# A change to a kernel

A Trainium2 kernel in raw Bass. Each change is traced through the code before it is run; then its result is given, and at the end why.

## The inputs

The reference program's inputs, by name, type and shape:

~~~text
L0_attn_x: float32 [1, 8192, 512]
L0_attn_in_proj_w: float32 [2, 2048, 512]
L0_attn_conv_w: float32 [2, 1024, 1, 4]
L0_attn_conv_b: float32 [2, 1024]
L0_attn_x_proj_w: float32 [2, 64, 1024]
L0_attn_dt_proj_w: float32 [2, 1024, 32]
L0_attn_dt_proj_b: float32 [2, 1024]
L0_attn_A_log: float32 [2, 1024, 16]
L0_attn_D: float32 [2, 1024]
L0_attn_out_proj_w: float32 [2, 512, 1024]
L0_ffn_ln_gamma: float32 [512]
L0_ffn_ln_beta: float32 [512]
L0_ffn_mu: float32 [512, 16, 16]
L0_ffn_scale: float32 [1]
L0_ffn_w1: float32 [16, 512, 128]
L0_ffn_b1: float32 [16, 128]
L0_ffn_w2: float32 [16, 128, 512]
L0_ffn_b2: float32 [16, 512]
~~~

## The kernel

This version passes the check below. Parts that the changes do not touch are left out, as marked.

~~~python
from contextlib import ExitStack
import concourse.bass as bass
from concourse import mybir
ALU = mybir.AluOpType
ACT = mybir.ActivationFunctionType
AX_X = mybir.AxisListType.X
F32 = mybir.dt.float32
P = 128
D_MODEL = 512
D_INNER = 1024
STATES = 16
TAPS = 4
RANK = 32
SEQ = 8192
LAYERS = 2
T = 512
J = T // P
NC = SEQ // T
KD = D_MODEL // P
NB = D_INNER // P
HB = NB // 2
GROUPS = 2 * STATES
SCANS = GROUPS * HB
XD = RANK + 2 * STATES
PAR = STATES + TAPS + 3
LN_EPS = 1e-5
NORM_EPS = 1e-12
EXPERTS = 16
# ... lines 29 to 44 stand in the diff
def timetable():
    at, end_of = 0.0, {}
    work, take = [[] for _ in range(SLOTS_BODY)], [[] for _ in range(2 * SLOTS_BODY)]
    w_at = [[] for _ in range(2 * PAIRS)]
    for i, (kind, x, earliest) in enumerate(ORDER):
        at = max(at, earliest)
        if kind == "conv":
            at = max(at, end_of["conv_half", x] + CONV_LAG)
        if kind == "x_proj":
            at = max(at, end_of["conv", NB - 1] + X_PROJ_LAG)
        if kind in ("turn_c", "delta_next"):
            at = max(at, end_of["x_proj", 0] + XDBL_LAG)
        slots = [int(at + q / RATE) for q in range(PRODUCTS[kind])]
        at += PRODUCTS[kind] / RATE
        for slot in sorted(set(slots)):
            lo = slots.index(slot)
            work[slot].append((kind, x, i, lo, lo + slots.count(slot)))
        end = end_of[kind, x] = slots[-1]
        if kind == "conv_half":
            take[end + TAKE_LAG - TAPS_LEAD].append(("taps", x, i))
        take[end + TAKE_LAG].append((kind, x, i))
        if kind.startswith("delta") and x % 2 == 1:
            for q, part in enumerate(("exp", "ln")):
                take[end + TAKE_LAG + 1 + q].append((part + kind[5:], x // 2, i))
            for q, part in enumerate(("sum", "product")):
                w_at[(end + W_LAG) // 2 + q].append((part + kind[5:], x // 2))
        if kind == "conv" and x % HB == HB - 1:
            take[end + TAKE_LAG].append(("silu_u", x // HB, i))
        if kind == "gate" and x % HB == HB - 1:
            take[end + TAKE_LAG].append(("silu_z", x // HB, i))
    return work, take, w_at, end_of
WORK, TAKE, W_AT, END_OF = timetable()
def tiles(first, last):
    kept = [i for i, (kind, _, _) in enumerate(ORDER) if not (first and kind in NOT_FIRST or last and kind in NOT_LAST)]
# ... lines 79 to 105 stand in the diff
        self.index = {t: i for i, t in enumerate(self.order)}
        self.by_dve, self.by_act, dve, act = {}, {}, 0, 0
        for t in self.order:
            self.by_dve[t], self.by_act[t] = dve, act
            if by_act(t):
                act += 1
# ... lines 112 to 123 stand in the diff
        self.layer = layer
        self.first, self.last = at_start and layer == 0, at_end and layer == LAYERS - 1
        self.enters, self.leaves = at_start and layer > 0, at_end and layer < LAYERS - 1
        self.layer_before = layer - self.enters
# ... lines 128 to 133 stand in the diff
    for layer in range(LAYERS):
        start, end = layer * NC, layer * NC + NC - 1
        run(start, Kind(layer, at_start=True))
        with eng.Fori(start + 1, end) as G:
            run(G, Kind(layer))
        run(end, Kind(layer, at_end=True))
def proj_base(G, kind):
    return PROJ_PROLOGUE if kind.first else G * PROJ_TILES + (PROJ_PROLOGUE + PROJ_FIRST - PROJ_TILES)
def turn_base(G, kind):
# ... lines 143 to 148 stand in the diff
    def ps(name, shape):
        return ctx.enter_context(nc.psum_tensor(name, shape, F32))
    def sem(name):
        return ctx.enter_context(nc.semaphore(name))
    w_in = sb("w_in", [P, KD, 2 * D_INNER])
    w_out = sb("w_out", [P, NB, D_MODEL])
    w_x = sb("w_x", [P, NB, XD])
    w_dt = sb("w_dt", [XD + 1, D_INNER])
    par = sb("par", [P, PAR, NB])
    neg_a = sb("neg_a", [P, STATES, NB])
    conv_diag = sb("conv_diag", [P, 2, TAPS, P])
    d_diag = sb("d_diag", [P, NB, P])
    ident = sb("ident_m", [P, P])
    zeros = sb("zeros_m", [P, NB * 3])
# ... lines 163 to 165 left out
    halo = sb("halo", [P, NB, 3])
    u = sb("u", [P, NB, T])
    delta = sb("delta", [P, NB, T])
    w = sb("w", [P, NB, T])
    zy = sb("zy", [P, NB, T])
    xdbl = sb("xdbl", [P, T])
    c_next = sb("c_next", [P, J, STATES])
    c_now = sb("c_now", [P, J, STATES])
    b_rep = sb("b_rep", [P, 4, T])
# ... lines 175 to 181 stand in the diff
    decay = ps("decay", [P, HB, T])
    turn = ps("turn", [P, TURNS, T])
    proj = ps("proj", [P, RING, T])
    conv_weights_in = sem("conv_weights_in")
    xproj_weights_in = sem("xproj_weights_in")
    delta_weights_in = sem("delta_weights_in")
    a_weights_in = sem("a_weights_in")
# ... lines 189 to 201 left out
    proj_done = sem("proj_done")
# ... lines 203 to 205 left out
    c_set = sem("c_set")
# ... lines 207 to 215 left out
    turn_full = sem("turn_full")
    x_done = sem("x_done")
    v_done = sem("v_done")
    vsum_set = sem("vsum_set")
    hlast_set = sem("hlast_set")
    block = ctx.enter_context(nc.Block())
    G_END = LAYERS * NC
    @block.sync
    def _(sp):
        sp.sem_inc(b_stored, 16)
        conv_par, dt_par, d_par = slice(STATES, STATES + TAPS + 1), slice(PAR - 2, PAR - 1), slice(PAR - 1, PAR)
# ... lines 227 to 231 left out
        def load_a(l):
            sp.dma_start(par[:, 0:STATES, :], d["par"][l, :, 0:STATES, :]).then_inc(a_weights_in, 16)
# ... lines 234 to 244 left out
        def load_x(dst, G, layer, done):
            if layer > 0:
                sp.wait_ge(out_stored, (G - NC + 1) * (KD * 16) + 16)
            sp.dma_start(dst[:], d["xt"][bass.ds(G, 1)].rearrange("a p k t -> (a p) k t")).then_inc(done, 16)
        def load_conv(X, layer):
            sp.wait_ge(convin_set, X * NB + C_XC)
            load_x(x_conv, X, layer, xconv_in)
        def load_b(G, k):
            sp.wait_ge(bu_set, G * PAIRS + (2 * (k - 4) + 2 + C_BU))
            if k == 0:
                sp.wait_ge(b_stored, G * 16 + 32)
            src = d["b_rows"][bass.ds(G, 1), k % STATES, :].rearrange("a t -> (a t)").partition_broadcast(P)
            sp.dma_start(b_rep[:, k % 4, :], src).then_inc(brep_in[k % 4], 16)
        def body(G, kind, before_last=False):
            new = kind.layer + 1
            next_but_one = kind.layer_next if not before_last else new
            for k in range(GROUPS):
# ... lines 262 to 273 left out
                if k == 25 and next_but_one < LAYERS and not kind.last:
                    load_conv(G + 2, next_but_one)
                if k == 27 and before_last and new < LAYERS:
# ... lines 277 to 281 left out
                if k == GROUPS - 1 and kind.enters:
# ... lines 283 to 294 left out
        for layer in range(LAYERS):
            start, end = layer * NC, layer * NC + NC - 1
            body(start, Kind(layer, at_start=True))
            with sp.Fori(start + 1, end - 1) as G:
                body(G, Kind(layer))
            body(end - 1, Kind(layer), before_last=True)
            body(end, Kind(layer, at_end=True))
        sp.wait_ge(out_stored, 16 + LAYERS * NC * KD * 16)
    @block.tensor
    def _(pe):
        pe.wait_ge(ident_set, 2)
        def parts(out, operands, part, count):
            for n in range(*part):
                lhs, rhs = operands(n)
                mm = pe.matmul(out[0:lhs.shape[1], :], lhs, rhs, start=n == 0, stop=n == count - 1)
            if part[1] == count:
                mm.then_inc(proj_full, 1)
        def conv_half(out, X, layer, b, part):
            if b == 0 and part[0] == 0:
                pe.wait_ge(conv_weights_in, layer * 32 + 32)
                pe.wait_ge(xconv_in, X * 16 + 16)
            parts(out, lambda k: (w_in[:, k, b * P:(b + 1) * P], x_conv[:, k, :]), part, KD)
        def conv(out, X, b, part):
            if part[0] == 0:
                pe.wait_ge(convin_set, X * NB + (b + 1 + C_XC))
            parts(out, lambda k: (conv_diag[:, b % 2, k, :], conv_in[:, b % 2, k:k + T]), part, TAPS)
        def x_proj(out, X, layer, part):
            if part[0] == 0:
                pe.wait_ge(xproj_weights_in, layer * 16 + 16)
                pe.wait_ge(u_set, X * 2 + 2)
            parts(out, lambda b: (w_x[:, b, :], u[:, b, :]), part, NB)
        def gate(out, G, layer, b, part):
            if b == 0 and part[0] == 0:
                pe.wait_ge(gate_weights_in, layer * 16 + 16)
                pe.wait_ge(xgate_in, G * 16 + 16)
            parts(out, lambda k: (w_in[:, k, D_INNER + b * P:D_INNER + (b + 1) * P], x_gate[:, k, :]), part, KD)
        def out_proj(out, ydone, layer, o, part):
            if o == 0 and part[0] == 0:
                pe.wait_ge(out_weights_in, layer * 16 + 16)
                pe.wait_ge(x_done, ydone)
            parts(out, lambda b: (w_out[:, b, o * P:(o + 1) * P], zy[:, b, :]), part, NB)
        def turn_c(out, X):
            pe.wait_ge(xdbl_set, X + 1)
            for j in range(J):
                mm = pe.transpose(out[:, j * P:(j + 1) * P], xdbl[:, j * P:(j + 1) * P], ident[:])
            mm.then_inc(proj_full, 1)
        def delta_proj(out, X, layer, b):
            pe.wait_ge(delta_weights_in, layer * 32 + 32)
            pe.wait_ge(xdbl_set, X + 1)
            pe.matmul(out, w_dt[:, b * P:(b + 1) * P], xdbl[0:XD + 1, :], start=True, stop=True).then_inc(proj_full, 1)
        def bank(G, kind, i):
# ... lines 346 to 362 stand in the diff
            for b in range(HB):
                mm = pe.transpose(out[:, b * P:(b + 1) * P], h[:, k % 2, b, j * P:(j + 1) * P], ident[:])
            mm.then_inc(turn_full, 1)
        def skip(out, G, layer, hf, j):
            pe.wait_ge(dd_set, layer + 1)
            pe.wait_ge(u_set, G * 2 + (hf + 1))
            for b in range(HB):
# ... lines 370 to 377 stand in the diff
        def turn_tile(G, kind, tile):
            what, x, j = tile
            out = turn_bank(G, kind, tile)
            if what == "skip":
                skip(out, G, kind.layer, x, j)
# ... lines 383 to 390 stand in the diff
            return proj[:, n % RING, :]
        X, n = 0, 0
        for b in range(0, NB, 2):
            for half in (b, b + 1):
                conv_half(prologue_bank(n), X, 0, half, (0, KD))
                n += 1
            for whole in (b, b + 1):
                conv(prologue_bank(n), X, whole, (0, TAPS))
                n += 1
        x_proj(prologue_bank(n), X, 0, (0, NB))
        n += 1
        turn_c(prologue_bank(n), X)
# ... lines 403 to 406 left out
        def body(G, kind):
            for s in range(SLOTS_BODY):
                for tile in TURN_AT[s]:
                    if tile in kind.turns.index:
                        turn_tile(G, kind, tile)
                for what, x, i, lo, hi in WORK[s]:
                    if not kind.has(what):
                        continue
                    out = bank(G, kind, i) if lo == 0 else proj[:, kind.place[i] % RING, :]
                    if what == "delta":
                        delta_proj(out, G, kind.layer, x)
                    if what == "delta_next":
                        delta_proj(out, G + 1, kind.layer_next, x)
                    if what == "conv_half":
                        conv_half(out, G + 1, kind.layer_next, x, (lo, hi))
                    if what == "conv":
                        conv(out, G + 1, x, (lo, hi))
                    if what == "out":
                        ydone = dve_base(G, kind) + (kind.turns.by_dve["y", 1, HB - 1] + 1 + C_TURN)
                        out_proj(out, ydone, kind.layer_before, x, (lo, hi))
                    if what == "x_proj":
                        x_proj(out, G + 1, kind.layer_next, (lo, hi))
                    if what == "turn_c":
                        turn_c(out, G + 1)
                    if what == "gate":
                        gate(out, G, kind.layer, x, (lo, hi))
        all_chunks(pe, body)
        end = Kind(LAYERS - 1, over=True)
        for tile in CARRIED:
            turn_tile(G_END, end, tile)
        done = proj_base(G_END - 1, end) + Kind(LAYERS - 1, at_end=True).n_tiles
        for o in range(KD):
            pe.wait_ge(proj_done, done + o + 1 - RING + C_PROJ)
            out_proj(proj[:, o % RING, :], dve_base(G_END, end) + END_TURNS.by_dve["y", 1, HB - 1] + 1 + C_TURN, LAYERS - 1, o, (0, NB))
    @block.scalar
    def _(act):
        act.sem_inc(proj_done, C_PROJ)
# ... lines 444 to 446 left out
        act.sem_inc(v_done, C_PROD)
# ... lines 448 to 452 left out
        def set_a(G, layer):
            act.wait_ge(a_weights_in, layer * 16 + 16)
            if layer > 0:
                act.wait_ge(decay_set, G * SLOTS_BODY)
            act.activation(neg_a[:], par[:, 0:STATES, :], ACT.Exp).then_inc(a_set, 1)
# ... lines 458 to 460 left out
        def clear_halo(layer, freed):
            act.wait_ge(proj_done, freed)
            act.copy(halo[:].rearrange("p b t -> p (b t)"), zeros[:]).then_inc(halo_set, 1)
            act.wait_ge(halo_set, layer + 1)
        def set_d(G, layer):
            act.wait_ge(skip_weights_in, layer * 16 + 16)
            if layer > 0:
                act.wait_ge(turn_full, turn_base(G - 1, Kind(layer - 1)) + ALL_TURNS.index["skip", 1, J - 1] + 1)
            for b in range(NB):
                ins = act.activation(d_diag[:, b, :], ident[:], ACT.Copy, scale=par[:, PAR - 1, b:b + 1])
            ins.then_inc(dd_set, 1)
        conv_bias = STATES + TAPS
        def taps(layer, b):
            if b == 0:
                act.wait_ge(conv_weights_in, layer * 32 + 32)
            for k in range(TAPS):
                act.activation(conv_diag[:, b % 2, k, :], ident[:], ACT.Copy, scale=par[:, STATES + k, b:b + 1])
        def conv_half(src, freed, X, b):
            act.wait_ge(proj_done, freed)
            act.copy(conv_in[:, b % 2, 0:3], halo[:, b, :])
            act.copy(conv_in[:, b % 2, 3:3 + T], src).then_inc(convin_set, 1)
            act.wait_ge(convin_set, X * NB + (b + 1 + C_XC))
            act.copy(halo[:, b, :], src[:, T - 3:T]).then_inc(proj_done, 1)
        def conv(src, X, skipped, b):
            act.wait_ge(w_set, X * NB + (b + 1))
            if skipped is not None:
                act.wait_ge(turn_full, skipped)
            act.activation(u[:, b, :], src, ACT.Identity, bias=par[:, conv_bias, b:b + 1]).then_inc(proj_done, 1)
        def silu_u(freed, hf):
            act.wait_ge(proj_done, freed)
            act.activation(u[:, hf * HB:hf * HB + HB, :], u[:, hf * HB:hf * HB + HB, :], ACT.Silu).then_inc(u_set, 1)
            exp_tables()
        def x_proj(src, X):
            act.wait_ge(b_stored, X * 16 + 16)
            act.copy(xdbl[0:XD, :], src[0:XD, :]).then_inc(xdbl_set, 1)
            act.wait_ge(xdbl_set, X + 1)
            act.dma_start(d["b_rows"][bass.ds(X, 1)].rearrange("a n t -> (a n) t"),
# ... lines 498 to 504 stand in the diff
                act.wait_ge(bu_set, X * PAIRS + (b // HB * (PAIRS // 2) - PAIRS // 2 + C_BU))
            act.activation(w[:, b, :], src, ACT.Abs)
            act.activation(delta[:, b, :], src, ACT.Relu).then_inc(proj_done, 1)
        def softplus_exp(X, freed, pair):
            act.wait_ge(proj_done, freed)
            act.activation(w[:, 2 * pair:2 * pair + 2, :], w[:, 2 * pair:2 * pair + 2, :], ACT.Exp, scale=-1.0).then_inc(exp_set, 1)
# ... lines 511 to 513 left out
        def gate(src, b):
            act.copy(zy[:, b, :], src).then_inc(proj_done, 1)
        def silu_z(freed, hf):
            act.wait_ge(proj_done, freed)
            act.activation(zy[:, hf * HB:hf * HB + HB, :], zy[:, hf * HB:hf * HB + HB, :], ACT.Silu).then_inc(z_set, 1)
            exp_tables()
        def out_proj(src, freed, G, o):
            act.wait_ge(out_stored, G * (KD * 16) + (o * 16 + 16))
            act.copy(stage[:], src).then_inc(proj_done, 1)
            act.wait_ge(proj_done, freed)
            act.dma_start(d["xt"][bass.ds(G + NC, 1), :, o, :].rearrange("a p t -> (a p) t"), stage[:]).then_inc(out_stored, 16)
        def decay_of(G, kind, k, b):
            hf, n = divmod(k, STATES)
            blk, s = hf * HB + b, HB * k + b
            act.wait_ge(scanned, G * SLOTS_BODY + (s + 1 - HB + C_SCAN))
            if n == 0:
# ... lines 530 to 548 stand in the diff
        exp_tables()
        X, n = 0, 0
        clear_halo(0, C_PROJ)
        def first_tile(n):
            act.wait_ge(proj_full, n + 1)
            return proj[:, n % RING, :]
        for b in range(0, NB, 2):
            taps(0, b)
            taps(0, b + 1)
            for half in (b, b + 1):
                conv_half(first_tile(n), n + C_PROJ, X, half)
                n += 1
            for whole in (b, b + 1):
                conv(first_tile(n), X, None, whole)
                n += 1
        for hf in range(2):
            silu_u(n + C_PROJ, hf)
        x_proj(first_tile(n), X)
# ... lines 567 to 572 stand in the diff
        for pair in range(HB // 2):
            softplus_exp(X, n + C_PROJ, pair)
            softplus_ln(X, pair)
        set_a(0, 0)
        set_d(0, 0)
        def take_tiles(G, position, kind, now, behind):
            for what, x, i in TAKE[position]:
                if what.startswith("taps"):
                    if kind.has("conv_half"):
                        taps(kind.layer_next, x)
                    continue
                if not kind.has({"silu_u": "conv", "silu_z": "gate", "exp": "delta", "ln": "delta",
                                 "exp_next": "delta_next", "ln_next": "delta_next"}.get(what, what)):
                    continue
                place = kind.place[i] - (kind.n_tiles if behind else 0)
                full = proj_base(*now) + (place + 1)
                freed = proj_base(*now) + (place + C_PROJ)
                src = proj[:, kind.place[i] % RING, :]
                if what not in ("silu_u", "silu_z", "exp", "ln", "exp_next", "ln_next"):
                    act.wait_ge(proj_full, full)
                if what == "delta":
                    delta_parts(src, G, x)
# ... lines 595 to 598 left out
                if what == "conv_half":
                    conv_half(src, freed, G + 1, x)
                if what == "conv":
                    conv(src, G + 1, turn_base(*now) + (now[1].turns.index["skip", x // HB, J - 1] + 1), x)
                if what == "silu_u":
                    silu_u(freed + 1, x)
                if what == "out":
                    out_proj(src, freed + 1, G - 1, x)
                if what == "x_proj":
                    x_proj(src, G + 1)
                if what == "turn_c":
                    turn_c(src, G + 1)
                if what == "delta_next":
                    delta_parts(src, G + 1, x)
# ... lines 613 to 615 left out
                    softplus_ln(G + 1, x)
                if what == "gate":
                    gate(src, x)
                if what == "silu_z":
                    silu_z(freed + 1, x)
        def body(G, kind):
            if kind.enters:
                set_a(G, kind.layer)
                set_d(G, kind.layer)
            if kind.leaves:
                clear_halo(kind.layer + 1, proj_base(G, kind) + C_PROJ)
            for k in range(GROUPS):
                for b in range(HB):
                    s = HB * k + b
                    decay_of(G, kind, k, b)
                    if b == 0 and k > 1:
# ... lines 632 to 642 stand in the diff
        all_chunks(act, body)
# ... lines 644 to 649 stand in the diff
            out_proj(proj[:, o % RING, :], base + o + 1 + C_PROJ, G_END - 1, o)
    @block.gpsimd
    def _(pool):
        pool.sem_inc(bu_set, C_BU)
        pool.sem_inc(w_set, C_W)
        pool.sem_inc(vsum_set, C_PROD)
        pool.memset(zeros[:], 0.0).then_inc(zeros_set, 1)
# ... lines 657 to 665 left out
        pool.affine_select(out=ident[:], in_=ident[:], compare_op=ALU.not_equal, fill=1.0, base=0,
                           pattern=[[-1, P]], channel_multiplier=1).then_inc(ident_set, 1)
        def sum_delta(X, pair):
            lo = 2 * pair
            pool.wait_ge(softplus_set, X * HB + (pair + 1))
            pool.tensor_tensor(delta[:, lo:lo + 2, :], delta[:, lo:lo + 2, :], w[:, lo:lo + 2, :], ALU.add).then_inc(delta_set, 1)
        def product(X, pair):
            lo = 2 * pair
            pool.wait_ge(delta_set, X * HB + (pair + 1))
            pool.wait_ge(u_set, X * 2 + (pair * 2 // HB + 1))
            pool.tensor_tensor(w[:, lo:lo + 2, :], delta[:, lo:lo + 2, :], u[:, lo:lo + 2, :], ALU.mult).then_inc(w_set, 2)
        def inputs(G, k, pr):
            hf, n = divmod(k, STATES)
            blk, s = hf * HB + 2 * pr, HB * k + 2 * pr
            if pr == 0:
                pool.wait_ge(brep_in[k % 4], G * (GROUPS * 4) + (k // 4 + 1) * 16)
            if n == 0:
                pool.wait_ge(w_set, G * NB + (blk + 2 + C_W))
# ... lines 684 to 695 stand in the diff
        def delta_w(G, what, pair):
            X = G + what.endswith("_next")
            if what.startswith("sum"):
                sum_delta(X, pair)
            else:
                product(X, pair)
        def body(G, kind):
            for p in range(PAIRS):
                for what, pair in W_AT[p]:
                    if kind.has(what.replace("sum", "delta").replace("product", "delta")):
# ... lines 706 to 719 stand in the diff
            dve.wait_ge(decay_set, G * SLOTS_BODY + (s + 1))
# ... lines 721 to 731 stand in the diff
        def add_state(G, kind, k, j):
            tile = "state", k, j
# ... lines 734 to 748 stand in the diff
            i = kind.turns.index[tile]
# ... lines 750 to 779 stand in the diff
    def __init__(self, eng, sem, base):
        self.eng, self.sem, self.base, self.n = eng, sem, base, 0
    def link(self, ins):
        ins.then_inc(self.sem, 1)
        self.n += 1
        self.eng.wait_ge(self.sem, self.base + self.n)
def makers(nc, ctx, tag):
    def sb(name, shape):
        return ctx.enter_context(nc.sbuf_tensor(name + tag, shape, F32))
# ... lines 789 to 793 left out
def build_identity(pool, ident, ident_set):
    pool.memset(ident[:], 0.0).then_inc(ident_set, 1)
    pool.wait_ge(ident_set, 1)
    pool.affine_select(out=ident[:], in_=ident[:], compare_op=ALU.not_equal, fill=1.0, base=0,
# ... lines 798 to 815 left out
def norm_input(nc, ctx, d, rstd, nmr):
    sb, ps, sem = makers(nc, ctx, "_n")
# ... lines 818 to 826 left out
    turn = ps("turn", [P, 2, KD, T])
# ... lines 828 to 834 left out
    def _(pool):
# ... lines 836 to 838 left out
    def _(sp):
# ... lines 840 to 845 left out
    def _(dve):
        dve.sem_inc(coef_set, 2)
        def step(i, s, live):
            if live[1]:
# ... lines 850 to 854 left out
                dve.scalar_tensor_tensor(nmr[:, bass.ds(c * J, J)], mv[:, s1, :, 0], -1.0, now, ALU.mult, ALU.mult).then_inc(coef_set, 1)
# ... lines 856 to 862 left out
    def _(act):
# ... lines 864 to 869 left out
        def step(i, s, live):
            if live[1]:
# ... lines 872 to 874 left out
                for j in range(J):
                    ins = act.activation(xn[:, s1, j, :], x[:, s1, j, :], ACT.Identity, scale=rstd[:, bass.ds(c * J + j, 1)],
# ... lines 877 to 882 left out
            if live[2]:
# ... lines 884 to 886 left out
                act.copy(xt[:, s], turn[:, s]).then_inc(xt_set, 1)
# ... lines 888 to 893 left out
    def _(pe):
# ... lines 895 to 905 left out
def moe_logits(nc, ctx, d, rstd, nmr, logits, run_top):
    sb, ps, sem = makers(nc, ctx, "_l")
# ... lines 908 to 911 left out
    scale = sb("scale", [P, 1])
# ... lines 913 to 948 left out
    def _(pool):
# ... lines 950 to 953 left out
        def step(i, s, live):
            if live[0]:
# ... lines 956 to 958 left out
                pool.tensor_tensor(x1[:, s], r[:, s], x[:, s], ALU.add).then_inc(x1_set, 1)
        pipelined(pool, 2, step)
    @block.sync
    def _(sp):
# ... lines 963 to 965 left out
        sp.dma_start(scale[:], d["scale"].partition_broadcast(P)).then_inc(small_in, 16)
        with sp.Fori(0, NC // 2) as pair:
            for s in range(2):
# ... lines 969 to 972 left out
                sp.dma_start(mt[:], d["xt"][bass.ds(c + LAYERS * NC, 1)].rearrange("a p k t -> (a p) k t")).then_inc(mt_in, 16)
    @block.vector
    def _(dve):
# ... lines 976 to 981 left out
        dve.tensor_tensor(mu_sq[:], mu[:], mu[:], ALU.mult).then_inc(sq_set, 1)
# ... lines 983 to 986 left out
        dve.tensor_tensor(mu[:], mu[:], mu_norm[:].unsqueeze(1).to_broadcast([P, KD, SLOTS]), ALU.mult).then_inc(mu_set, 1)
        def step(i, s, live):
            if live[0]:
                dve.wait_ge(res_set, i + 1)
                dve.wait_ge(x1_set, i + 1)
                for j in range(J):
                    dve.wait_ge(ta_set, i * J + (j + 2))
                    dve.tensor_tensor(r[:, s, j, :], ta[:, j % 2, :], res[:, j, :], ALU.add).then_inc(r_set, 1)
# ... lines 995 to 1004 left out
            if live[0]:
# ... lines 1006 to 1009 left out
                dve.scalar_tensor_tensor(nb1[:], mv[:, :, 0], -1.0, r1[:], ALU.mult, ALU.mult).then_inc(coef_set, 1)
            if live[1]:
# ... lines 1012 to 1015 left out
                dve.tensor_tensor(q[:], q[:], r2[:], ALU.mult).then_inc(q_set, 1)
# ... lines 1017 to 1044 left out
    def _(act):
# ... lines 1046 to 1099 left out
    def _(pe):
# ... lines 1101 to 1141 left out
def moe_dispatch(nc, ctx, d, logits, run_top, slot_out):
    sb, ps, sem = makers(nc, ctx, "_d")
# ... lines 1144 to 1163 left out
    sums = ps("sums", [P, 2, D_MODEL])
    den = ps("den", [P, 2, 512])
    turn = ps("turn", [P, 4, 512])
# ... lines 1167 to 1172 left out
    diff_set, e_set, summed = sem("diff_set"), sem("e_set"), sem("summed")
# ... lines 1174 to 1178 left out
    def _(pool):
# ... lines 1180 to 1184 left out
    def _(sp):
# ... lines 1186 to 1195 left out
        with sp.Fori(1, NC // 2) as pair:
            i = 2 * pair
            for s in range(2):
                sp.wait_ge(summed, i + (s + 1))
                sp.dma_start(xh[:, s], d["xh"][bass.ds(i + s, 1)].rearrange("a p j d -> (a p) j d")).then_inc(xh_in[s], 16)
    @block.vector
    def _(dve):
# ... lines 1203 to 1213 left out
        dve.tensor_copy(top_rep[:].rearrange("p (h s) -> p h s", h=2), turn[:, 2:4, 0:P]).then_inc(top_rep_set, 1)
# ... lines 1215 to 1223 left out
        dve.wait_ge(summed, NC + 2)
# ... lines 1225 to 1235 left out
        dve.tensor_tensor(slot_out[:], turn[:, 2:4, :], b2[:], ALU.add).then_inc(out_set, 1)
        dve.wait_ge(out_set, 1)
    @block.scalar
    def _(act):
        act.sem_inc(e_set, 2)
        with act.Fori(0, NC // 2) as pair:
            i = 2 * pair
            for s in range(2):
                c = i + s
                act.wait_ge(diff_set, c + 3)
                act.wait_ge(summed, c + 1)
# ... lines 1247 to 1255 left out
    def _(pe):
# ... lines 1257 to 1266 left out
        pe.sem_inc(summed, 2)
# ... lines 1268 to 1272 left out
        with pe.Fori(0, NC // 2) as pair:
            i = 2 * pair
            for s in range(2):
# ... lines 1276 to 1282 left out
                mm.then_inc(summed, 1)
# ... lines 1284 to 1299 left out
def moe_combine(nc, ctx, d, logits, slot_out):
    sb, ps, sem = makers(nc, ctx, "_c")
# ... lines 1302 to 1314 left out
    mul, add = sb("mul", [P, J]), sb("add", [P, J])
    y = sb("y", [P, 2, J, D_MODEL])
    turn = ps("turn", [P, 2, T])
# ... lines 1318 to 1329 left out
    def _(pool):
# ... lines 1331 to 1343 left out
    def _(sp):
# ... lines 1345 to 1359 left out
    def _(dve):
# ... lines 1361 to 1366 left out
        def variance(c, hf):
# ... lines 1368 to 1374 left out
            dve.tensor_tensor(var[:, js], var[:, js], rden[:, js], ALU.mult).then_inc(var_set, 1)
        def coefficients(c, hf):
# ... lines 1377 to 1381 left out
            dve.scalar_tensor_tensor(add[:, js], mv[:, js, 0], -1.0, mul[:, js], ALU.mult, ALU.mult).then_inc(coef_set, 1)
        tops(0, 0)
        def step(i, s, live):
# ... lines 1385 to 1392 left out
            if live[0]:
# ... lines 1394 to 1396 left out
                dve.tensor_copy(et[:, s], turn[:]).then_inc(et_set, 1)
        pipelined(dve, 2, step, ahead=1)
    @block.scalar
    def _(act):
# ... lines 1401 to 1425 left out
    def _(pe):
# ... lines 1427 to 1471 left out
def kernel(**inputs):
# ... lines 1473 to 1500 left out
    for name, v in arrays.items():
        v = _np.ascontiguousarray(v)
        ins[f"in_{name}_dram"] = v
        args.append(nc.dram_tensor(f"in_{name}_dram", v.shape, _mybir.dt.from_np(v.dtype), kind="ExternalInput").ap())
    args.append(nc.dram_tensor("out_0_dram", (SEQ, D_MODEL), F32, kind="ExternalOutput").ap())
# ... lines 1506 to 1508 left out
~~~

## The check

Each version is built for the chip and then run in the instruction-level simulator with its race detector on. The run must end, and the outputs must be finite and agree with the reference within bounds. A version can fail by a data race, a semaphore race, a deadlock, NaN or inf, wrong values, a read of memory that it has not written, or a refusal by the build. The simulator fills memory that was never written with NaN and refuses most reads of bytes that still belong to an earlier tile. The race detector takes semaphore waits and drains, with what follows from them, as order. Queue order serves between TensorE's matmuls and transposes, except in the row-tile case below; on another engine it does not order a compute instruction's write after an earlier compute instruction's read, whatever the distance. It also counts as data races, when nothing orders them, two engines on one PSUM bank and 32-partition quadrant, reads included; two matmuls from different row tiles of one tiling mode into one bank and quadrant; and two Pool instructions in which different Q7 cores both read or both write the same 16 partitions, the cores being counted from each operand's start partition. A wait on an engine's compute instruction covers its earlier compute instructions. Most reads of SBUF or PSUM bytes last written under another tensor's name are refused, padding included.

## Change 1, to the kernel above

~~~diff
--- before.py
+++ after.py
@@ -29,16 +29,16 @@
 SLOTS = 256
 HID = 128
 RING = 2
-ORDER = [("conv_half", 0, 0), ("conv_half", 1, 0), ("delta", 4, 6), ("conv", 0, 8), ("conv_half", 2, 0), ("delta", 5, 0),
-         ("conv", 1, 0), ("out", 0, 17), ("delta", 6, 0), ("out", 1, 0), ("out", 2, 0), ("delta", 7, 0), ("out", 3, 0),
-         ("gate", 0, 0), ("gate", 1, 0), ("gate", 2, 0), ("gate", 3, 0), ("conv_half", 3, 0), ("conv", 2, 0),
-         ("conv_half", 4, 0), ("conv", 3, 0), ("gate", 4, 0), ("conv_half", 5, 0), ("gate", 5, 0), ("conv", 4, 73),
-         ("conv_half", 6, 0), ("conv", 5, 0), ("conv_half", 7, 0), ("conv", 6, 0), ("gate", 6, 0), ("conv", 7, 0),
-         ("gate", 7, 0), ("x_proj", 0, 0), ("turn_c", 0, 0)] + [("delta_next", b, 0) for b in range(HB)]
+ORDER = [("conv_half", 0, 0), ("delta", 4, 0), ("conv_half", 1, 0), ("delta", 5, 0), ("conv", 0, 0), ("conv_half", 2, 0),
+         ("delta", 6, 0), ("conv", 1, 0), ("conv_half", 3, 0), ("delta", 7, 0), ("conv", 2, 0), ("conv_half", 4, 0), ("conv", 3, 0),
+         ("conv_half", 5, 0), ("conv", 4, 0), ("conv_half", 6, 0), ("conv", 5, 0), ("conv_half", 7, 0), ("conv", 6, 0),
+         ("conv", 7, 0), ("out", 0, 0), ("x_proj", 0, 0), ("turn_c", 0, 0), ("out", 1, 0), ("delta_next", 0, 0), ("out", 2, 0),
+         ("delta_next", 1, 0), ("out", 3, 0), ("delta_next", 2, 0), ("gate", 0, 0), ("delta_next", 3, 0)] + [
+         ("gate", b, 0) for b in range(1, NB)]
 PRODUCTS = {"delta": 1, "conv_half": KD, "conv": TAPS, "out": NB, "x_proj": NB, "delta_next": 1, "turn_c": 1, "gate": KD}
 SLOTS_BODY = GROUPS * HB
 PAIRS = SLOTS_BODY // 2
-RATE = 1.4
+RATE = 1.17
 TAKE_LAG, TAPS_LEAD, W_LAG, X_PROJ_LAG, XDBL_LAG, CONV_LAG, PROD_LAG = 4, 2, 10, 5, 3, 4, 3
 NOT_FIRST = ("out",)
 NOT_LAST = ("conv_half", "conv", "x_proj", "delta_next", "turn_c")
@@ -79,27 +79,35 @@
     return {i: n for n, i in enumerate(kept)}, len(kept)
 PROJ_TILES, PROJ_FIRST = tiles(False, False)[1], tiles(True, False)[1]
 PROJ_PROLOGUE = 2 * NB + 1 + 1 + HB
-BY_ACT = (2, 5, 8, 11, 13)
-Y0_AT = (80, 82, 84, 86)
-Y1_AT = (6, 8, 10, 12)
-SKIP_AT = (0, 15)
+Y0_AT = (116, 118, 120, 122)
+Y1_AT = (20, 22, 24, 26)
+SKIP_AT = (0, 8)
 TURNS = 2
+SUM_LAG = 1
 def turn_tiles():
-    order = [[] for _ in range(SLOTS_BODY)]
+    order, carried = [[] for _ in range(SLOTS_BODY)], []
     for s in range(SLOTS_BODY):
-        k, j = divmod(s, J)
+        k, j = divmod(s - SUM_LAG, J)
         order[s].append(("state", (k - 1) % GROUPS, j))
-        if k in SKIP_AT:
-            order[s].append(("skip", SKIP_AT.index(k), j))
+        if k < 1:
+            carried.append(order[s][-1])
+        if s // J in SKIP_AT:
+            order[s].append(("skip", SKIP_AT.index(s // J), s % J))
         if s in Y0_AT:
             order[s].append(("y", 0, Y0_AT.index(s)))
         if s in Y1_AT:
             order[s].append(("y", 1, Y1_AT.index(s)))
-    return order
-TURN_AT = turn_tiles()
-CARRIED = [("state", GROUPS - 1, j) for j in range(J)] + [("y", 1, b) for b in range(HB)]
+            carried.append(order[s][-1])
+    return order, carried
+TURN_AT, CARRIED = turn_tiles()
+V_AT = (0, 3)
 def by_act(tile):
-    return tile[0] == "skip" or tile[0] == "state" and tile[1] % STATES in BY_ACT
+    return tile[0] == "skip" or tile[0] == "state" and tile[2] == V_AT[tile[1] % 2]
+V_TAKE = [[] for _ in range(SLOTS_BODY)]
+for slot, tiles_at in enumerate(TURN_AT):
+    V_TAKE[min(slot + PROD_LAG, SLOTS_BODY - 1)].extend(tile for tile in tiles_at if by_act(tile))
+HALF_C = STATES // 2
+C_AT = (108, 10)
 class Turns:
     def __init__(self, order):
         self.order = order
@@ -112,12 +120,28 @@
             else:
                 dve += 1
         self.n_dve, self.n_act = dve, act
-ADDS = {k: (k // STATES * len(BY_ACT) + BY_ACT.index(k % STATES)) * 2 for k in range(GROUPS) if k % STATES in BY_ACT}
-ADDS_ALL = 2 * len(ADDS)
+        self.before, self.at_end = {}, [None] * TURNS
+        for t in self.order:
+            self.before[t], self.at_end[BANK[t]] = self.at_end[BANK[t]], t
+HALF_Q = STATES // 2
+def sums():
+    at, carried = [[] for _ in range(PAIRS)], []
+    for q in range(GROUPS // 2):
+        mine = [(4 * q + 11, ("pair", q))] if q % HALF_Q else []
+        if q % HALF_Q == HALF_Q - 1:
+            mine.append((4 * q + 13, ("join", q // HALF_Q)))
+        for p, op in mine:
+            at[p % PAIRS].append(op)
+            if p >= PAIRS:
+                carried.append(op)
+    return at, carried
+SUM_AT, SUMS_CARRIED = sums()
+SUMS = [op for at in SUM_AT for op in at]
+SUMS_FIRST = [op for op in SUMS if op not in SUMS_CARRIED]
 EVERY = [tile for slot in TURN_AT for tile in slot]
+BANK = {tile: i % TURNS for i, tile in enumerate(EVERY)}
 ALL_TURNS, FIRST_TURNS, END_TURNS = Turns(EVERY), Turns([tile for tile in EVERY if tile not in CARRIED]), Turns(CARRIED)
 TURN_TILES, TURN_FIRST = len(ALL_TURNS.order), len(FIRST_TURNS.order)
-V_TILES = ALL_TURNS.n_act
 C_SCAN, C_HS, C_BU, C_XC, C_Z, C_Y, C_W, C_PROJ, C_TURN, C_PROD, C_DEC = 8, 2, PAIRS, NB, 2, NB, NB, 8, 8, 8, SLOTS_BODY
 class Kind:
     def __init__(self, layer, at_start=False, at_end=False, over=False):
@@ -128,6 +152,7 @@
         self.layer_next = layer + self.leaves
         self.place, self.n_tiles = tiles(self.first, self.last)
         self.turns = FIRST_TURNS if self.first else END_TURNS if over else ALL_TURNS
+        self.sums = SUMS_FIRST if self.first else SUMS_CARRIED if over else SUMS
     def has(self, what):
         return not (self.first and what in NOT_FIRST or self.last and what in NOT_LAST)
 def all_chunks(eng, run):
@@ -143,6 +168,10 @@
     return 0 if kind.first else G * TURN_TILES + (TURN_FIRST - TURN_TILES)
 def dve_base(G, kind):
     return 0 if kind.first else G * ALL_TURNS.n_dve + (FIRST_TURNS.n_dve - ALL_TURNS.n_dve)
+def act_base(G, kind):
+    return 0 if kind.first else G * ALL_TURNS.n_act + (FIRST_TURNS.n_act - ALL_TURNS.n_act)
+def sum_base(G, kind):
+    return 0 if kind.first else G * len(SUMS) + (len(SUMS_FIRST) - len(SUMS))
 def mamba_stack(nc, ctx, d):
     def sb(name, shape):
         return ctx.enter_context(nc.sbuf_tensor(name, shape, F32))
@@ -175,7 +204,8 @@
     bu = sb("bu", [P, 4, 2, T])
     h = sb("h", [P, 2, HB, T])
     h_last = sb("h_last", [P, GROUPS * HB])
-    prod = sb("prod", [P, J, HB * P])
+    prod = sb("prod", [P, 2, 2, HB * P])
+    acc_v = sb("acc_v", [P, 2, HB * P])
     acc = sb("acc", [P, 2, J, HB * P])
     stage = sb("stage", [P, T])
     spare = sb("spare_m", [P, 1])
@@ -346,17 +376,16 @@
             pe.wait_ge(proj_done, proj_base(G, kind) + (kind.place[i] + 1 - RING + C_PROJ))
             return proj[:, kind.place[i] % RING, :]
         def turn_bank(G, kind, tile):
-            i = kind.turns.index[tile]
-            if not kind.first or i >= TURNS:
-                turns, dve, act = kind.turns, dve_base(G, kind), G * V_TILES
-                if i < TURNS:
-                    turns, dve, act = ALL_TURNS, dve - ALL_TURNS.n_dve, act - V_TILES
-                user = turns.order[i - TURNS]
-                if by_act(user):
-                    pe.wait_ge(v_done, act + (turns.by_act[user] + 1 + C_PROD))
-                else:
-                    pe.wait_ge(x_done, dve + (turns.by_dve[user] + 1 + C_TURN))
-            return turn[:, i % TURNS, :]
+            turns, dve, act = kind.turns, dve_base(G, kind), act_base(G, kind)
+            user = turns.before[tile]
+            if user is None and not kind.first:
+                turns, dve, act = ALL_TURNS, dve - ALL_TURNS.n_dve, act - ALL_TURNS.n_act
+                user = turns.at_end[BANK[tile]]
+            if user is not None and by_act(user):
+                pe.wait_ge(v_done, act + (turns.by_act[user] + 1 + C_PROD))
+            if user is not None and not by_act(user):
+                pe.wait_ge(x_done, dve + (turns.by_dve[user] + 1 + C_TURN))
+            return turn[:, BANK[tile], :]
         def turn_states(out, G, k, j):
             if j == 0:
                 pe.wait_ge(scanned, G * SLOTS_BODY + (HB * k + HB + C_SCAN))
@@ -370,8 +399,8 @@
                 mm = pe.matmul(out[:, b * P:(b + 1) * P], u[:, hf * HB + b, j * P:(j + 1) * P], d_diag[:, hf * HB + b, :],
                                start=True, stop=True)
             mm.then_inc(turn_full, 1)
-        def turn_y(out, summed, hf, b):
-            pe.wait_ge(x_done, summed)
+        def turn_y(out, joined, hf, b):
+            pe.wait_ge(vsum_set, joined)
             for j in range(J):
                 mm = pe.transpose(out[:, j * P:(j + 1) * P], acc[:, hf, j, b * P:(b + 1) * P], ident[:])
             mm.then_inc(turn_full, 1)
@@ -383,8 +412,7 @@
             if what == "state":
                 turn_states(out, G - (tile in CARRIED), x, j)
             if what == "y":
-                last = "state", x * STATES + STATES - 1, J - 1
-                turn_y(out, dve_base(G, kind) + (kind.turns.by_dve[last] + 1 + C_TURN), x, j)
+                turn_y(out, sum_base(G, kind) + (kind.sums.index(("join", x)) + 1 + C_PROD), x, j)
         def prologue_bank(n):
             if n >= RING:
                 pe.wait_ge(proj_done, n + 1 - RING + C_PROJ)
@@ -498,7 +526,6 @@
                           xdbl[RANK:RANK + STATES, :]).then_inc(b_stored, 16)
             act.copy(spare[:], src[:, 0:1]).then_inc(proj_done, 1)
         def turn_c(src, X):
-            act.wait_ge(c_set, X + 1)
             act.copy(c_next[:], src.rearrange("p (j r) -> p j r", j=J)[:, :, RANK + STATES:XD]).then_inc(proj_done, 1)
         def delta_parts(src, X, b):
             if b % HB == 0:
@@ -530,19 +557,25 @@
                 act.wait_ge(delta_set, G * HB + (blk // 2 + 1))
             act.activation(decay[:, b, :], delta[:, blk, :], ACT.Exp,
                            scale=neg_a[:, n, blk:blk + 1]).then_inc(decay_set, 1)
-        def product(G, kind, k, j):
-            tile = "state", k, j
+        def product(G, kind, tile):
+            _, k, j = tile
+            q, n = k // 2, k % STATES
             act.wait_ge(turn_full, turn_base(G, kind) + (kind.turns.index[tile] + 1))
-            if k == BY_ACT[0]:
-                act.wait_ge(c_set, G + 2)
-            if j % 2 == 0:
-                act.wait_ge(vsum_set, G * ADDS_ALL + (ADDS[k] + j // 2 - 1 + C_PROD))
-            act.activation(prod[:, j, :], turn[:, kind.turns.index[tile] % TURNS, :], ACT.Copy,
-                           scale=c_now[:, j, k % STATES:k % STATES + 1]).then_inc(v_done, 1)
-        def copy_skip(G, kind, hf, j):
-            tile = "skip", hf, j
+            if k == 0 or k == HALF_C:
+                act.wait_ge(c_set, 2 * G + (k // HALF_C + 1))
+            if k % 2 == 0 and not (kind.first and q < 2):
+                old = (q - 2) % (GROUPS // 2)
+                reader = "pair", old + (old % HALF_Q == 0)
+                act.wait_ge(vsum_set, sum_base(G, kind) + (kind.sums.index(reader) + 1 + C_PROD))
+            act.activation(prod[:, q % 2, k % 2, :], turn[:, BANK[tile], :], ACT.Copy,
+                           scale=c_now[:, j, n:n + 1]).then_inc(v_done, 1)
+        def copy_skip(G, kind, tile):
+            _, hf, j = tile
             act.wait_ge(turn_full, turn_base(G, kind) + (kind.turns.index[tile] + 1))
-            act.copy(acc[:, hf, j, :], turn[:, kind.turns.index[tile] % TURNS, :]).then_inc(v_done, 1)
+            act.copy(acc[:, hf, j, :], turn[:, BANK[tile], :]).then_inc(v_done, 1)
+        def take_c(part):
+            lo = part * HALF_C
+            act.copy(c_now[:, :, lo:lo + HALF_C], c_next[:, :, lo:lo + HALF_C]).then_inc(c_set, 1)
         def save_last(G, k):
             act.wait_ge(scanned, G * SLOTS_BODY + (HB * k + HB + C_SCAN))
             act.copy(h_last[:, HB * k:HB * k + HB], h[:, k % 2, :, T - 1]).then_inc(hlast_set, 1)
@@ -567,6 +600,9 @@
         n += 1
         turn_c(first_tile(n), X)
         n += 1
+        act.wait_ge(proj_done, n + C_PROJ)
+        take_c(0)
+        take_c(1)
         for b in range(HB):
             delta_parts(first_tile(n), X, b)
             n += 1
@@ -632,11 +668,21 @@
                         save_last(G, k - 2)
                     if b == 0 and k < 2 and not kind.first:
                         save_last(G - 1, GROUPS + k - 2)
-                    k_now, j = divmod(s - PROD_LAG, J)
-                    if k_now - 1 in ADDS:
-                        product(G, kind, k_now - 1, j)
-                    if k_now in SKIP_AT:
-                        copy_skip(G, kind, SKIP_AT.index(k_now), j)
+                    for tile in V_TAKE[s]:
+                        if tile[0] == "skip":
+                            copy_skip(G, kind, tile)
+                        elif tile in kind.turns.index:
+                            product(G, kind, tile)
+                    if s == C_AT[1] and not kind.first:
+                        act.wait_ge(x_done, dve_base(G, kind) + (kind.turns.by_dve["state", GROUPS - 1, 2] + 1 + C_TURN))
+                        act.wait_ge(v_done, act_base(G, kind) + (kind.turns.by_act["state", GROUPS - 1, 3] + 1 + C_PROD))
+                        take_c(1)
+                    if s == C_AT[0] and not kind.last:
+                        last = "state", STATES + HALF_C - 1, 2
+                        act.wait_ge(x_done, dve_base(G, kind) + (kind.turns.by_dve[last] + 1 + C_TURN))
+                        act.wait_ge(v_done, act_base(G, kind) + (kind.turns.by_act["state", last[1], 3] + 1 + C_PROD))
+                        act.wait_ge(proj_done, proj_base(G, kind) + (kind.place[ORDER.index(("turn_c", 0, 0))] + 1 + C_PROJ))
+                        take_c(0)
                     if not kind.first:
                         take_tiles(G - 1, SLOTS_BODY + s, Kind(kind.layer_before), (G, kind), True)
                     take_tiles(G, s, kind, (G, kind), False)
@@ -644,6 +690,9 @@
         last = Kind(LAYERS - 1, at_end=True)
         for position in range(SLOTS_BODY, 2 * SLOTS_BODY):
             take_tiles(G_END - 1, position, last, (G_END - 1, last), False)
+        for tile in CARRIED:
+            if by_act(tile):
+                product(G_END, Kind(LAYERS - 1, over=True), tile)
         for o in range(KD):
             base = proj_base(G_END - 1, last) + last.n_tiles
             act.wait_ge(proj_full, base + o + 1)
@@ -684,12 +733,24 @@
             pool.wait_ge(scanned, G * SLOTS_BODY + (s - 6 + C_SCAN))
             pool.tensor_tensor(bu[:, s // 2 % 4, :, :], w[:, blk:blk + 2, :],
                                b_rep[:, k % 4, :].unsqueeze(1).to_broadcast([P, 2, T]), ALU.mult).then_inc(bu_set, 1)
-        def add_products(G, kind, k, jp):
-            lo = 2 * jp
-            pool.wait_ge(v_done, G * V_TILES + (kind.turns.by_act["state", k, lo + 1] + 1 + C_PROD))
-            pool.wait_ge(x_done, dve_base(G, kind) + (kind.turns.by_dve["state", k - 1, lo + 1] + 1 + C_TURN))
-            pool.tensor_tensor(acc[:, k // STATES, lo:lo + 2, :], acc[:, k // STATES, lo:lo + 2, :], prod[:, lo:lo + 2, :],
-                               ALU.add).then_inc(vsum_set, 1)
+        def scaled(G, kind, tile, carried):
+            turns, base = kind.turns, act_base(G, kind)
+            if carried and tile not in CARRIED:
+                turns, base = ALL_TURNS, base - ALL_TURNS.n_act
+            return base + (turns.by_act[tile] + 1 + C_PROD)
+        def add_pair(G, kind, op):
+            q, done = op[1], sum_base(G, kind) + kind.sums.index(op) + C_PROD
+            pool.wait_ge(vsum_set, done)
+            pool.wait_ge(v_done, scaled(G, kind, ("state", 2 * q + 1, V_AT[1]), op in SUMS_CARRIED))
+            more = prod[:, 0] if q % HALF_Q == 1 else acc_v[:]
+            pool.tensor_tensor(acc_v[:], more, prod[:, q % 2], ALU.add).then_inc(vsum_set, 1)
+        def join(G, kind, op):
+            hf, done = op[1], sum_base(G, kind) + kind.sums.index(op) + C_PROD
+            pool.wait_ge(vsum_set, done)
+            last = "state", hf * STATES + STATES - 1, 2
+            pool.wait_ge(x_done, dve_base(G, kind) + (kind.turns.by_dve[last] + 1 + C_TURN))
+            both = acc[:, hf, V_AT[0]:V_AT[1] + 1:V_AT[1] - V_AT[0], :]
+            pool.tensor_tensor(both, both, acc_v[:], ALU.add).then_inc(vsum_set, 1)
         for pair in range(HB // 2):
             sum_delta(0, pair)
             product(0, pair)
@@ -706,14 +767,22 @@
                         delta_w(G, what, pair)
                 k, pr = divmod(p, 2)
                 inputs(G, k, pr)
-                if k - 2 in ADDS:
-                    add_products(G, kind, k - 2, pr)
+                for op in SUM_AT[p]:
+                    if op in kind.sums and op[0] == "pair":
+                        add_pair(G, kind, op)
+                    if op in kind.sums and op[0] == "join":
+                        join(G, kind, op)
         all_chunks(pool, body)
+        end = Kind(LAYERS - 1, over=True)
+        for op in SUMS_CARRIED:
+            if op[0] == "pair":
+                add_pair(G_END, end, op)
+            else:
+                join(G_END, end, op)
     @block.vector
     def _(dve):
         dve.sem_inc(scanned, C_SCAN)
         dve.sem_inc(x_done, C_TURN)
-        dve.sem_inc(c_set, 1)
         dve.wait_ge(zeros_set, 4)
         def scan(G, kind, k, b):
             s = HB * k + b
@@ -721,11 +790,9 @@
             dve.wait_ge(bu_set, G * PAIRS + (s // 2 + 1 + C_BU))
             if b == 0:
                 dve.wait_ge(hlast_set, G * GROUPS + (k - 2 + 1 + C_HS))
-                if k > 1:
-                    dve.wait_ge(turn_full, turn_base(G, kind) + (kind.turns.index["state", k - 2, J - 1] + 1))
-                elif not kind.first:
-                    tile = "state", k - 2 + GROUPS, J - 1
-                    dve.wait_ge(turn_full, turn_base(G, kind) + (kind.turns.index[tile] + 1 - (1 - k) * TURN_TILES))
+                tile = "state", (k - 2) % GROUPS, J - 1
+                if tile in kind.turns.index:
+                    dve.wait_ge(turn_full, turn_base(G, kind) + (kind.turns.index[tile] + 1))
             start = zeros[:, 0:1] if kind.first or kind.enters else h_last[:, s:s + 1]
             dve.tensor_tensor_scan(h[:, k % 2, b, :], decay[:, b, :], bu[:, s // 2 % 4, b % 2, :], start,
                                    ALU.mult, ALU.add).then_inc(scanned, 1)
@@ -734,15 +801,16 @@
             hf, n = divmod(k, STATES)
             i = kind.turns.index[tile]
             dve.wait_ge(turn_full, turn_base(G, kind) + (i + 1))
-            scalar, src, out = c_now[:, j, n:n + 1], turn[:, i % TURNS, :], acc[:, hf, j, :]
-            if n == 0:
-                dve.wait_ge(v_done, G * V_TILES + (kind.turns.by_act["skip", hf, j] + 1 + C_PROD))
-            elif k - 1 in ADDS:
-                dve.wait_ge(vsum_set, G * ADDS_ALL + (ADDS[k - 1] + j // 2 + 1 + C_PROD))
-            elif tile in CARRIED:
-                dve.wait_ge(x_done, dve_base(G, kind) + (ALL_TURNS.by_dve["state", k - 1, j] + 1 + C_TURN - ALL_TURNS.n_dve))
+            scalar, src, out = c_now[:, j, n:n + 1], turn[:, BANK[tile], :], acc[:, hf, j, :]
+            if k == 0 or k == HALF_C:
+                dve.wait_ge(c_set, 2 * G + (k // HALF_C + 1))
+            before = "state", k - 1 - by_act(("state", k - 1, j)), j
+            if before[1] < hf * STATES:
+                dve.wait_ge(v_done, act_base(G, kind) + (kind.turns.by_act["skip", hf, j] + 1 + C_PROD))
+            elif tile in CARRIED and before not in CARRIED:
+                dve.wait_ge(x_done, dve_base(G, kind) + (ALL_TURNS.by_dve[before] + 1 + C_TURN - ALL_TURNS.n_dve))
             else:
-                dve.wait_ge(x_done, dve_base(G, kind) + (kind.turns.by_dve["state", k - 1, j] + 1 + C_TURN))
+                dve.wait_ge(x_done, dve_base(G, kind) + (kind.turns.by_dve[before] + 1 + C_TURN))
             dve.scalar_tensor_tensor(out, src, scalar, out, ALU.mult, ALU.add).then_inc(x_done, 1)
         def gate_y(G, kind, tile):
             _, hf, b = tile
@@ -750,30 +818,22 @@
             blk = hf * HB + b
             dve.wait_ge(turn_full, turn_base(G, kind) + (i + 1))
             dve.wait_ge(z_set, (G - (tile in CARRIED)) * 2 + (hf + 1 + C_Z))
-            dve.tensor_tensor(zy[:, blk, :], turn[:, i % TURNS, :], zy[:, blk, :], ALU.mult).then_inc(x_done, 1)
-        def turn_now(G, kind):
-            if not kind.first:
-                dve.wait_ge(x_done, dve_base(G, kind) + (kind.turns.by_dve["state", GROUPS - 1, J - 1] + 1 + C_TURN))
-                dve.wait_ge(v_done, G * V_TILES + C_PROD)
-            dve.tensor_copy(c_now[:], c_next[:]).then_inc(c_set, 1)
-            dve.wait_ge(c_set, G + 2)
+            dve.tensor_tensor(zy[:, blk, :], turn[:, BANK[tile], :], zy[:, blk, :], ALU.mult).then_inc(x_done, 1)
         def body(G, kind):
             for s in range(SLOTS_BODY):
                 k, j = divmod(s, J)
-                if s == J:
-                    turn_now(G, kind)
                 scan(G, kind, k, j)
                 for tile in TURN_AT[s]:
                     what, x, at = tile
-                    if tile in kind.turns.index and what == "state" and x not in ADDS:
+                    if tile in kind.turns.index and what == "state" and not by_act(tile):
                         add_state(G, kind, x, at)
                     if tile in kind.turns.index and what == "y":
                         gate_y(G, kind, tile)
         all_chunks(dve, body)
         for tile in CARRIED:
-            if tile[0] == "state":
+            if tile[0] == "state" and not by_act(tile):
                 add_state(G_END, Kind(LAYERS - 1, over=True), tile[1], tile[2])
-            else:
+            if tile[0] == "y":
                 gate_y(G_END, Kind(LAYERS - 1, over=True), tile)
 LOWEST = -3.4e38
 class Chain:
~~~

### Trace

**Step 1, the hunks in order.**
- ORDER and RATE 1.17: new product timetable, so WORK, TAKE, W_AT move.
- Turn tables: BY_ACT is gone; state tiles slip one slot (SUM_LAG), `Y1_AT = (20, 22, 24, 26)`, SKIP_AT (0, 8). Act now takes one j of every state (`V_AT`), three slots later (`V_TAKE`).
- Turns gains `before`, `at_end`; BANK is fixed per tile over the 2 turn banks. SUM_AT holds pair and join ops for Pool.
- Kind gains `sums`; `act_base` and `sum_base` are new.
- `prod` becomes [P,2,2,512], `acc_v` [P,2,512] is new.
- PE: `turn_bank` waits on `before`; `turn_y` waits on vsum_set.
- Act: `product`, `copy_skip`, `take_c` (c_now in halves, c_set).
- Pool: `add_pair`, `join` on vsum_set.
- DVE: scan's turn_full wait, `add_state` and `gate_y`; `turn_now` is gone.

**Step 2, timetable.** Does a list index overrun? The products add to 145, and 1/1.17 = 0.855 slot each. By hand: conv 7 ends at slot 57, out 0 at 64, x_proj at 70, turn_c is pushed to 73, out 3 ends at 95, gate 0 at 99, delta_next 3 at 100, gate 7 at 124. WORK has 128 slots, so this fits; the last take is at position 128, inside the 256 of `take`. delta_next 3 reaches W_AT at 110//2 = 55 and 56, below 64.

**Step 3, zy under the new order.** Can gate overwrite zy while out reads it? out 3 is taken at 99, where Act runs `act.wait_ge(proj_full, full)`; gate 0 is taken at 103, later on Act. That proj_full wait covers the out matmuls. y0 at 116 needs silu_z of half 0: gate 3 ends at 110, taken at 114, so z_set arrives.

**Step 4, space.** Each of prod's two forms is 8192 bytes per partition; acc_v adds 4096. The printed tensors, without lines 163 to 165, sum with it to 64+ KiB of weights and constants plus the chunk buffers: w_in 32768, w_out 16384, w_x 2048, w_dt 4096, par 736, neg_a 512, conv_diag 4096, d_diag 4096, ident 512, zeros 96 give 65344; halo 96, u/delta/w/zy 65536, xdbl 2048, c_next and c_now 512, b_rep 8192, bu 16384, h 16384, h_last 512, prod 8192, acc_v 4096, acc 16384, stage 2048, spare 4 give 140388. Total 205732 of the 229376 active bytes. Lines 163 to 165 are left out, as are buffers outside this function, so the full total cannot be formed. PSUM is 4 + 2 + 2 = 8 banks.

**Step 5, counters.** ALL_TURNS has 32 act states + 8 skips = 40 act tiles. Carried tiles are state (30,3), states (31,0..3) and the four y1 tiles; of these only (31,3) is Act's. FIRST has 39. V_TAKE keeps tile order, the clamp at 127 included, so v_done follows by_act. SUM_AT in a full body: p=3 pair 14, p=7 pair 15, p=9 join 1, p=15 pair 1, and so on; pair 1 has index 3. Pool runs them in that order. Counts agree.

**Step 6, prod reuse: can the wait close a circle?** Act's `product` for even k waits for the reader two pairs back:
`reader = "pair", old + (old % HALF_Q == 0)`.
For k=4, q=2: old = 0, so the reader is pair 1. Tile (4,0): slot s with divmod(s-1,4) = (5,0), s = 21, taken at Act slot 24. Act therefore stops at slot 24, after issuing decay 24, until Pool has done pair 1.
Pair 1 sits at p = 4·1+11 = 15. In Pool's body `inputs(G, k, pr)` runs before the SUM_AT loop; for p = 15, k = 7, pr = 1, s = 30, and its wait is
`pool.wait_ge(scanned, G * SLOTS_BODY + (s - 6 + C_SCAN))`.
With the initial 8 removed, 24 scans of this body are needed: scans 0 to 23.

**Step 7, can DVE reach scan 23?** DVE's body at each s issues scan(s), then the tiles of TURN_AT[s]. Tile indices in a full body: slots 0 to 3 hold state and skip, 0..7; slots 4 to 19 hold 8..23; slot 20 holds state (3,3) = 24 and y(1,0) = 25; slot 21 state (4,0) = 26, bank 0; slot 22 state (4,1) = 27, bank 1, and y(1,1) = 28, bank 0.
At DVE slot 22, scan 22 issues, add_state (4,1) runs, then `gate_y` for (1,1) waits turn_full for tile 28. Scan 23 stands behind that wait on the same queue, so 23 scans are done.

**Step 8, can PE produce tile 28?** `turn_bank` takes `user = turns.before[tile]`, which for tile 28 in bank 0 is tile 26, state (4,0). `by_act` is true (j = 0 = V_AT[0]), so PE waits v_done for product (4,0). That is the instruction Act holds in step 6. The circle:
- PE y(1,1) waits for Act product (4,0);
- Act product (4,0) waits for Pool pair 1;
- Pool inputs p=15 waits for DVE scan 23;
- DVE scan 23 stands behind gate_y(1,1), which waits for PE y(1,1).

**Step 9, is any edge loose?** Could pair 1 have been counted already? vsum needs sum_base + 3 + 1 + 8; only Pool adds to it after the initial 8, and indices 0 to 2 are done, one short. Could Pool's scanned wait be met by an older value? Before the body it stands at G·128 + 8, and 23 scans bring it to G·128 + 31 against the G·128 + 32 required. Short by one. The waits are unconditional on a full body, and no other engine increments scanned.

**Step 10, the first body.** In body 0 the y1 tiles are carried and absent. State (4,2) is idx 29, bank 1, preceded by (4,1), a DVE tile; only (4,3) at slot 24, idx 30, bank 0, needs (4,0). DVE thus issues scan 23, Pool passes p=15, and the jam does not form there. It forms in body G = 1, the first trip of the loop.

**Step 11, remaining places.** take_c(1) at slot 10 waits x_done for (31,2) and v_done for (31,3): slots 3 and 4, the latter taken at 7, so both precede it. Reads of c_now[8..15] by k = 8 wait c_set 2G+2. The join operand is a step-3 slice of acc in SBUF, two 512-element rows, legal for Pool. No earlier fault appears in body 0.

**Step 12, weighing.** The four waits of step 8 close on every schedule, since each engine issues its queue in order. No race or wrong value was found ahead of it, and nothing printed makes the build refuse. The forecast is a hang in chunk 1, with PE, Act, Pool and DVE waiting on each other.

Verdict before the run: it deadlocks (chance of passing: 4 in 100).

### Result

The version deadlocked.

~~~text
DeadlockException: Deadlock detected!
simulate(): machine quiescent with 11 timeline(s) still parked — deadlock:
  Core 0: PL waits for DVE, DVE waits for PE, PE waits for ACT, ACT waits for PL.
  The program has branches, so an instruction said to be still to come may never run.
  Core 0: PL is stuck at I-13721 (TensorTensor, kernel.py:734): scanned (Sem147) is 159 and must be >= 160. DVE I-16002 (TensorScalarPtr, kernel.py:797) adds 1 on each pass of its loop, and DVE is stuck in that loop at I-16299; 639 more instructions would add to it.
  Core 0: DVE is stuck at I-16299 (EventSemaphore, just before kernel.py:821): turn_full (Sem148) is 163 and must be >= 164. PE I-2388 (Matmult, kernel.py:393) adds 1 on each pass of its loop, and PE is stuck in that loop at I-2699; 728 more instructions would add to it.
  Core 0: PE is stuck at I-2699 (EventSemaphore, just before kernel.py:405): v_done (Sem150) is 56 and must be >= 57. ACT I-912
~~~

## Trying a fix

Steps 6 to 9 found this circle: PL at scanned 159 against 160 is Pool's input 15 in chunk 1, DVE at turn_full 163 against 164 is gate_y (1,1), and PE at v_done 56 against 57 lacks Act's product (4,0); the message is cut at ACT. Pair 1 needs an earlier place. Act's clear_halo has a second wait on work behind it.

~~~diff
--- before.py
+++ after.py
@@ -128,5 +128,5 @@
     at, carried = [[] for _ in range(PAIRS)], []
     for q in range(GROUPS // 2):
-        mine = [(4 * q + 11, ("pair", q))] if q % HALF_Q else []
+        mine = [(4 * q + 10, ("pair", q))] if q % HALF_Q else []
         if q % HALF_Q == HALF_Q - 1:
             mine.append((4 * q + 13, ("join", q // HALF_Q)))
@@ -660,5 +660,5 @@
                 set_d(G, kind.layer)
             if kind.leaves:
-                clear_halo(kind.layer + 1, proj_base(G, kind) + C_PROJ)
+                clear_halo(kind.layer + 1, proj_base(G, kind) + C_PROJ - 1)
             for k in range(GROUPS):
                 for b in range(HB):
~~~

Pair 1 now follows input 14, which needs 22 scans where DVE has 23; product (3,3) is taken at Act slot 23, so nothing new is missing. The carried set and all totals stay. clear_halo in chunk 15 would have waited for gate 7, taken only at position 128 behind it; one count less still covers every halo copy. The main risk is the left-out weight loads at the layer change, which may assume the old product order. Chance of passing: 66 in 100.

The patched version passed the check.

The run confirms that both waits are met and that the left-out loads at the layer change still work; it was not run on a chip. The patch cures the circle and keeps the change: of the sums only the pair sums move, one Pool step earlier, and their `v_done` waits stay. The `clear_halo` hunk was not tested alone, so its need rests on the count. The printed code shows no further place to mend.

## Why change 1 failed

The deciding rule comes from the code and the message: each engine issues its queue in order, and a circle of waits stays closed when no increment from outside it can meet one of them.

In the earlier kernel `ADDS[2]` is 0, so the first product's `vsum_set` wait asked only for the previous chunk's sums. Its last product tile, `delta_next`, was also taken within the body, so `clear_halo` at the next body's start waited for nothing behind it.

A chip would hang too, since the debugging page of the Trainium skill names unsatisfiable semaphore waits as a cause of hangs.

The trace in hindsight. The forecast was right. Steps 6 to 9 decided it, and step 10's choice of chunk 1 fits the counts in the message.

Step 4 is false in "64+ KiB of weights and constants": its own sum, 65344 bytes, is below 65536. The full total rests on left-out lines, as it says.

Step 2's gate 7, taken at position 128, was not followed: that is position 0 of the next body, behind `clear_halo` on Act's own queue. By the count, Act would also block itself at G=15; no run showed that fault, since the failing version stopped in chunk 1.

The first run already settled that the space fits, since the version was built and simulated. The pass of the patched version settles what that run left open: the waits of `take_c` hold beyond chunk 1.

To carry over. When a change gives an engine a new wait for another engine's work, follow that wait through every queue, including the unrelated instruction standing ahead of the awaited one, and count semaphores in the first full loop body as well as the shortened first one. When work moves past the end of a body, recheck the waits at the start of the next.
